# A change to a kernel

A Trainium2 kernel in raw Bass. Each change is traced through the code before it is run; then its result is given, and at the end why.

## The inputs

The reference program's inputs, by name, type and shape:

~~~text
L0_attn_hidden_states: float32 [1, 2048, 1024]
L0_attn_wq: float32 [1024, 1024]
L0_attn_bq: float32 [1024]
L0_attn_wk: float32 [1024, 1024]
L0_attn_bk: float32 [1024]
L0_attn_wv: float32 [1024, 1024]
L0_attn_bv: float32 [1024]
L0_attn_wl: float32 [1024, 1024]
L0_attn_bl: float32 [1024]
L0_ffn_w1: float32 [2752, 1024]
L0_ffn_w2: float32 [2752, 1024]
L0_ffn_w3: float32 [1024, 2752]
~~~

## The kernel

This version passes the check below. Parts that the changes do not touch are left out, as marked.

~~~python
from contextlib import ExitStack
import numpy as np
import concourse.bass as bass
from concourse import mybir
F32 = mybir.dt.float32
F16 = mybir.dt.float16
I32 = mybir.dt.int32
I8 = mybir.dt.int8
ALU = mybir.AluOpType
ACT = mybir.ActivationFunctionType
AX = mybir.AxisListType
P = 128
QUAD = 32
BANK = 512
# ... lines 15 to 18 left out
BLOCK = 64
# ... lines 20 to 26 left out
def strict_compare(bound):
# ... lines 28 to 30 left out
    for k in range(2000):
# ... lines 32 to 34 left out
        if best is None or off < best[0]:
# ... lines 36 to 46 left out
class Count:
    def __init__(self, sem):
        self.sem, self.base, self.off = sem, 0, 0
    def at(self, base):
        self.base, self.off = base, 0
    def mark(self, ins):
        self.off += 1
        return ins.then_inc(self.sem, 1)
    def wait(self, eng):
        eng.wait_ge(self.sem, self.base + self.off)
def layer(nc, x, wq, bq, wk, bk, wv, bv, w1, w2, w3, out):
    TOK, E = x.shape[-2:]
    FF = w1.shape[0]
    HD = QUAD
    HEADS = E // HD
    C = E // P
    T = TOK // P
    SB = TOK // BANK
    ST_BLOCK = BANK // P
    FT = FF // P
    REST = FF - FT * P
    NB = E // BLOCK
    HALVES = E // BANK
    GROUP = 2
# ... lines 71 to 74 left out
    with ExitStack() as whole:
        def sem(name):
            return whole.enter_context(nc.semaphore(name))
        def keep(name, shape, dt=F32):
            return whole.enter_context(nc.sbuf_tensor(name, shape, dt))
        bank = whole.enter_context(nc.psum_tensor("bank", [P, 8, BANK], F32))
# ... lines 81 to 96 left out
        row_max = keep("row_max", [P, QUAD])
        row_sum = keep("row_sum", [P, QUAD])
        inv_sum = keep("inv_sum", [P, QUAD])
# ... lines 100 to 124 left out
def attention(nc, g):
    C, T, E, NB, FT, REST, HEADS, HD, ST_BLOCK = (g[k] for k in "C T E NB FT REST HEADS HD ST_BLOCK".split())
    bank, ident, sem = g["bank"], g["ident"], g["sem"]
# ... lines 128 to 136 left out
    with ExitStack() as mine:
        def sb(name, shape, dt=F32):
            return mine.enter_context(nc.sbuf_tensor(name, shape, dt))
        wT_hi = sb("wT_hi", [P, 3, C, E], F16)
        wT_lo = sb("wT_lo", [P, 3, C, E], F16)
        lo_sum = sb("lo_sum", [P, 2])
        def words(par, m):
            return w12T[:, par, m].rearrange("p i c s -> p (i c s)").bitcast(F32)
        GROUPS = 6
        scales = sb("scales", [P, 2, GROUPS])
# ... lines 147 to 150 left out
        bias = sb("bias", [P, 3, E])
        x_nat = sb("x_nat", [P, 2, E])
        xT_hi = sb("xT_hi", [P, 2, C, P], F16)
        xT_lo = sb("xT_lo", [P, 2, C, P], F16)
        qT = sb("qT", [P, QUAD // 2, HEADS, 2])
# ... lines 156 to 181 left out
        held = sem("held")
# ... lines 183 to 186 left out
        def moments(dve, rows, part, mv, ve, ready, scale=1.0):
            for h in range(2):
                last = nc.vector.bn_stats(part[:, h], rows[:, h * BANK:(h + 1) * BANK])
            seq.mark(last)
            seq.wait(dve)
            dve.sem_inc(held, 1)
            seq.mark(nc.vector.bn_aggr(mv[:], part[:].rearrange("p h s -> p (h s)")))
# ... lines 194 to 205 left out
        def turn(rows, done, to=TURN):
            for h in range(2):
                for c in range(4 * h, 4 * h + 4):
                    last = nc.tensor.transpose(bank[:, to + h, (c % 4) * P:(c % 4 + 1) * P], rows[:, c * P:(c + 1) * P], ident[:])
                last.then_inc(done, 1)
        def split_hi(act, n, hi, turned, hi_done, at=TURN):
            for h in range(2):
                act.wait_ge(turned, 2 * n + h + 1)
                nc.scalar.activation(hi[:, 4 * h:4 * h + 4].rearrange("p c s -> p (c s)"), bank[:, at + h],
                                     ACT.Copy, scale=X_SCALE).then_inc(hi_done, 1)
# ... lines 216 to 221 left out
        SLOTS = 3
        PAIRS = C // 2
# ... lines 224 to 228 left out
        LO_SQUARES = 6
        TOPS = 7
        X_TURN = GROUPS * PAIRS % SLOTS * 2
        def pair_of(n):
            g, i = divmod(n, PAIRS)
            m, half = divmod(g, 2)
            return g, m, (slice(None), m, slice(2 * i, 2 * i + 2), slice(half * BANK, half * BANK + BANK))
        def pair_banks(n):
            return bank[:, n % SLOTS * 2:n % SLOTS * 2 + 2]
        with (nc.sbuf_tensor("w_raw1", [P, C, E], F32) as w_raw1, nc.sbuf_tensor("w_raw2", [P, C - 2, E], F32) as w_raw2,
# ... lines 239 to 249 left out
            def wait_part(eng, g, j):
                eng.wait_ge(w_in[g // 2][g % 2 * GROUP_PARTS + j], 16 if g < 4 else 16 * (P // QUAD))
            @block.sync
            def _(sp):
# ... lines 254 to 257 left out
                by_dim = w_qkv[2].rearrange("(h t a) e -> t a h e", h=HEADS, a=P // QUAD)
                for k in range(LOADS):
                    for a in (0, 2, 1, 3):
                        sp.dma_start(raw_rows(2, k)[a * QUAD:(a + 1) * QUAD], by_dim[k, a]).then_inc(w_in[2][k], 16)
# ... lines 262 to 264 left out
                for m in (2, 0, 1):
                    to = bias[:, m] if m < 2 else qT[:].rearrange("p t h u -> p (t h u)")
                    sp.dma_start(to, b_qkv[m].rearrange("(o n) -> o n", o=1).to_broadcast([P, E])).then_inc(bias_in[m // 2], 16)
            @block.gpsimd
            def _(pool):
# ... lines 270 to 281 left out
                nc.gpsimd.tensor_copy(bias[:, 2].rearrange("p (d h) -> p h d", h=HEADS),
                                      qT[:].rearrange("p t h u -> p (t h u)").rearrange("p (h d) -> p h d", d=HD)).then_inc(bias_turned, 1)
# ... lines 284 to 340 left out
            def _(act):
# ... lines 342 to 348 left out
                for n in range(GROUPS * PAIRS):
# ... lines 350 to 356 left out
                    nc.scalar.activation(wT_hi[dst], pair_banks(n), ACT.Copy, scale=w_scale[:, g:g + 1]).then_inc(w_hi_done, 1)
                split_hi(act, 0, xT_hi[:, 0], x_turned, x_hi_done, X_TURN)
            @block.tensor
            def _(pe):
                def square_lo(n):
                    _, m, (_, _, cs, cols) = pair_of(n)
                    for c in range(cs.start, cs.stop):
                        for at in range(cols.start, cols.stop, P):
                            lo = wT_lo[:, m, c, at:at + P]
                            end = n == GROUPS * PAIRS - 1 and c + 1 == cs.stop and at + P == cols.stop
                            done = nc.tensor.matmul(bank[:, LO_SQUARES, 0:P], lo, lo, start=n == 0 and c == 0 and at == 0, stop=end)
                    if n == GROUPS * PAIRS - 1:
                        done.then_inc(lo_looked, 1)
# ... lines 370 to 377 left out
                for n in range(GROUPS * PAIRS):
# ... lines 379 to 382 left out
                    for c in range(2):
                        for j in range(GROUP_PARTS):
                            if i == 0 and c == 0:
                                wait_part(pe, g, j)
                            last = nc.tensor.transpose(pair_banks(n)[:, c, j * P:(j + 1) * P],
                                                       raw_rows(m, g % 2 * GROUP_PARTS + j)[:, (2 * i + c) * P:(2 * i + c + 1) * P], ident[:])
                    last.then_inc(w_turned, 1)
# ... lines 390 to 393 left out
                    if n == 1:
                        spread_row(0)
                    if i == 3 and g + 1 < GROUPS:
                        turn_top(g + 1)
                    if i == 0 and g > 0:
                        spread_row(g)
                pe.wait_ge(w_lo_done, GROUPS * PAIRS - SLOTS + 1)
                pe.wait_ge(normed, 1)
                turn(x_nat[:, 0], x_turned, X_TURN)
                for n in range(GROUPS * PAIRS - SLOTS, GROUPS * PAIRS):
                    pe.wait_ge(w_lo_done, n + 1)
                    square_lo(n)
                pe.wait_ge(lo_sum_ready, 1)
                nc.tensor.matmul(bank[0:1, TOPS, 0:1], lo_sum[:, 0:1], ones[:, 0:1], start=True, stop=True).then_inc(lo_added, 1)
        qkv = sb("qkv", [P, E])
        codes2 = sb("codes2", [P, E])
        x_res = sb("x_res", [P, E])
        x2_hi = sb("x2_hi", [P, C, P], F16)
        x2_lo = sb("x2_lo", [P, C, P], F16)
        x2_half = sb("x2_half", [P, E], F16)
# ... lines 414 to 438 stand in the diff
        res_done = sem("res_done")
        x1_out = sem("x1_out")
        var2_ready = sem("var2_ready")
        rstd2_ready = sem("rstd2_ready")
        normed2 = sem("normed2")
        x2_turned = sem("x2_turned")
        x2_hi_done = sem("x2_hi_done")
        x2_lo_done = sem("x2_lo_done")
        x2_out = sem("x2_out")
        ff_in = [sem("ff_in0"), sem("ff_in1")]
        absmax_done = sem("absmax_done")
        code_in = [sem(f"code_in{v}") for v in range(EARLY)]
        first_inv = sem("first_inv")
        first_divided = sem("first_divided")
        level_sign = sem("level_sign")
        level_ready = sem("level_ready")
        level_added = sem("level_added")
        codes = [words(0, 0), words(0, 1), codes2[:]]
        ratio, level = words(1, 0), words(1, 1)
        STEP_LEVELS = 3
# ... lines 459 to 463 left out
        scores = mixing.rearrange("p (t h) -> p t h", h=HEADS)
        context = mixing.rearrange("p (t d) -> p t d", d=HD)
        last_mixing = bank[:, 6:8].rearrange("p b n -> p (b n)")
        def scores_of(n):
            return last_mixing.rearrange("p (t h) -> p t h", h=HEADS) if isinstance(n, int) and n == T else scores
        def context_of(n):
            return last_mixing.rearrange("p (t d) -> p t d", d=HD) if isinstance(n, int) and n == T else context
        quadrants = [slice(a * QUAD, (a + 1) * QUAD) for a in range(P // QUAD)]
        HALF = QUAD // 2
        LOOP = (T - 4) // 2
        MARKS = 8
        MIX_FROM = 40
# ... lines 476 to 479 left out
        def first_steps(step):
            step(0, 0, None, attend=False, end=False)
            step(1, 1, None, end=False)
        def middle_steps(eng, step, feed):
            with eng.Fori(0, LOOP) as it:
                for u in range(2):
                    step(it * 2 + 2 + u, u, it)
            last_steps(step, feed)
        def last_steps(step, feed):
            step(T - 2, 0, None, ahead=feed)
# ... lines 490 to 497 left out
        FIRST_LOOKS = 4
        assert 3 * (FT + 1) == 3 * FIRST_LOOKS + 9 * LOOP and REST
        def looks(n, u, it):
            if it is not None:
                places = [u * IN_LOOP[0] + k for k in range(IN_LOOP[u])]
                return [(it * 3 + (2 * FIRST_LOOKS + q) // 3, (2 * FIRST_LOOKS + q) % 3, it * 9 + 2 * FIRST_LOOKS + q, P, q % 2,
                         it * (5, 4)[q % 2] + FIRST_LOOKS + q // 2 + 1, 1 + (q == 0)) for q in places]
            if n < 2:
                return [(j // 3, j % 3, j, P, j % 2, j // 2 + 1, 1) for j in range(FIRST_LOOKS * n, FIRST_LOOKS * (n + 1))]
            first = 2 * FIRST_LOOKS + 9 * LOOP
            return [(j // 3, j % 3, j, P if j < 3 * FT else REST, (j + 1 - first) % 2,
                     (5, 4)[(j + 1 - first) % 2] * LOOP + FIRST_LOOKS + (j - first) // 2 + 1, 1)
                    for j in range(first, first + FIRST_LOOKS)] if n == T - 2 else []
        def turn_high2(eng, n):
            eng.wait_ge(x2_out, 32 * (n + 1))
            eng.wait_ge(x2_hi_done, n + 1)
            eng.sem_inc(held, 1)
            eng.dma_start_transpose(x2_hi[:], x2_half[:]).then_inc(x2_turned, 16)
        def turn_low2(eng, n):
            eng.wait_ge(x2_lo_done, n + 1)
            eng.sem_inc(held, 1)
            eng.dma_start_transpose(x2_lo[:], x2_low).then_inc(x2_turned, 16)
        def store_x2(eng, n):
            eng.wait_ge(x2_turned, 32 * (n + 1))
            eng.sem_inc(held, 1)
            for dram, part in ((x2_hi_dram, x2_hi), (x2_lo_dram, x2_lo)):
                eng.dma_start(dram[bass.ds(n * P, P), :], part[:].rearrange("p c s -> p (c s)")).then_inc(x2_out, 16)
        def sync(sp, feed):
            def load_ff(tile, m, j, rows, slot, times, behind):
                first = tile * P
                sp.wait_ge(absmax_done, j + behind)
                if m == 2:
                    sp.sem_inc(held, 1)
                if m < 2:
                    sp.dma_start(ff_raw[0:rows, slot], (w1, w2)[m][bass.ds(first, rows), :]).then_inc(ff_in[slot], 16)
                else:
                    sp.dma_start(ff_raw[:, slot, 0:C * rows].rearrange("p (t h) -> p t h", t=C),
                                 w3.rearrange("(t p) h -> p t h", p=P)[:, :, bass.ds(first, rows)]).then_inc(ff_in[slot], 16)
            def step(n, u, it, project=True, normalize=True, attend=True, end=True, feed=None, ahead=None):
                todo = looks(n, u, it)
                for look in todo[:2]:
                    load_ff(*look)
                if end:
# ... lines 541 to 543 left out
                if normalize and not (it is None and n + 2 >= T):
                    sp.wait_ge(x_turned, 2 * n + 2)
                    load_x(sp, n + 2, u)
                if feed:
                    sp.wait_ge(projected, 6 * n + 2)
# ... lines 549 to 554 left out
                if end:
                    sp.wait_ge(x2_turned, 32 * (n - 1))
                    sp.sem_inc(held, 1)
                for look in todo[4:]:
                    load_ff(*look)
                if end and attend:
                    load_res(sp, n - 1)
                if feed:
                    store_x2(sp, n - 2)
                    sp.wait_ge(projected, 6 * n + 4)
                    next(feed)
                if it is None and n == 0:
# ... lines 567 to 571 left out
            def tail(feed):
                sp.wait_ge(projected, 6 * T)
# ... lines 574 to 579 left out
                sp.sem_inc(held, 1)
# ... lines 581 to 586 left out
            sp.sem_inc(x2_out, 32)
# ... lines 588 to 590 left out
        def gpsimd(pool, feed):
            def step(n, u, it, project=True, normalize=True, attend=True, end=True, feed=None, ahead=None):
                if feed:
                    next(feed)
                if end:
# ... lines 596 to 598 left out
                if end:
                    inv_std2(n - 2)
                if attend:
# ... lines 602 to 604 left out
                if end:
                    low2(n - 2)
                if attend:
# ... lines 608 to 610 left out
                if attend:
# ... lines 612 to 614 left out
                if ahead:
                    next(ahead)
# ... lines 617 to 629 left out
                        pool.wait_ge(level_added, adds_before(at))
                    nc.gpsimd.tensor_tensor(codes[v], codes[v], level, ALU.add).then_inc(level_added, 1)
            def residual(n):
                pool.wait_ge(ctx_ready, n + 1)
                pool.wait_ge(res_in, 16 * (n + 1))
                rows = x_res[:].rearrange("p (h u d) -> p h u d", u=2, d=HD)
                nc.gpsimd.tensor_tensor(rows, rows, flipped[:].rearrange("p (h d u) -> p h u d", d=HD, u=2), ALU.add).then_inc(res_done, 1)
            def inv_std2(n):
                pool.wait_ge(var2_ready, n + 1)
                nc.gpsimd.tensor_tensor(rstd2[:], var_eps2[:], power[:, 0:1], ALU.pow).then_inc(rstd2_ready, 1)
            def low2(n):
                pool.wait_ge(x2_hi_done, n + 1)
                nc.gpsimd.tensor_tensor(x2_low, x_res[:], x2_half[:], ALU.subtract).then_inc(x2_lo_done, 1)
            def tail(feed):
                residual(T - 2)
                next(feed)
                inv_std2(T - 2)
                next(feed)
                low2(T - 2)
                next(feed)
                residual(T - 1)
# ... lines 651 to 657 stand in the diff
                i = 2 * m + h
                cols = slice(h * BANK, (h + 1) * BANK)
                if m > 0 and h == 0:
                    dve.wait_ge((None, q_ready, k_ready)[m], n + 1)
                if m == 0 and h == 0 and not (it is None and n == 0):
                    dve.wait_ge(v_ready, n)
                dve.wait_ge(projected, 6 * n + i + 1)
                nc.vector.scalar_tensor_tensor(qkv[:, cols], bank[:, (6 * u + i) % PROJ_RING], un_scale[:, i:i + 1],
                                               bias[:, m, cols], ALU.mult, ALU.add).then_inc(evacuated, 1)
            def look_at(tile, m, j, rows, slot, times, behind):
                dve.wait_ge(ff_in[slot], 16 * times)
                if m < 2:
                    part, blocks = slice(0, rows), NB
                else:
                    part, blocks = slice(0, P), C * rows // BLOCK
                if rows == P:
                    to = absmax[:].rearrange("p t m b -> p (t m b)")[:, bass.ds(j * NB, NB)]
                else:
                    to = absmax[part, tile, m, 0:NB] if m < 2 else absmax[:, tile, m, 0::P // rows]
                nc.vector.tensor_reduce(to, ff_raw[part, slot, 0:blocks * BLOCK].rearrange("p (b e) -> p b e", e=BLOCK),
                                        AX.X, ALU.max, apply_absolute_value=True).then_inc(absmax_done, 1)
            def step(n, u, it, project=True, normalize=True, attend=True, end=True, feed=None, ahead=None):
                todo = looks(n, u, it)
# ... lines 681 to 683 left out
                if it is not None:
                    seq.at(before_loop + it * (2 * MARKS) + u * MARKS)
                if attend:
                    evacuate(n - 1, 1 - u, it, 2, 1)
# ... lines 688 to 691 left out
                if normalize:
                    norm_stats(dve, n + 1, 1 - u, (n + 1) // 2 + 1 if it is None else it + 2 + u)
                if end:
                    moments2(n - 2)
                if normalize and not attend:
                    norm_apply(dve, n + 1, 1 - u)
                    look()
                if project:
                    evacuate(n, u, it, 0, 0)
                if attend:
                    center(n, 0)
                if feed:
                    next(feed)
                if normalize and attend:
                    norm_apply(dve, n + 1, 1 - u)
                look()
                if attend:
                    flip_probs(n, 0, end)
                if end:
                    norm2(n - 2)
                if attend:
                    center(n, 1)
                if project:
                    evacuate(n, u, it, 0, 1)
                if feed:
                    next(feed)
                if normalize:
                    split_lo(dve, n + 1, xT_lo[:, 1 - u], xT_hi[:, 1 - u], x_hi_done, x_lo_done)
                if attend:
# ... lines 721 to 728 stand in the diff
                    next(feed)
                if attend:
                    sum_rows()
                look()
                if project:
                    evacuate(n, u, it, 1, 0)
                look()
                if ahead:
                    dve.wait_ge(absmax_done, 3 * FT + 3 + 2)
                    next(ahead)
                if attend:
                    weigh(n - 1, 0)
                if project:
                    evacuate(n, u, it, 1, 1)
                    dve.wait_ge(evacuated, 6 * n + 4)
                    nc.vector.transpose(kT[:].rearrange("p t h u -> p h t u"),
                                        qkv[:].rearrange("p (h d) -> p h d", d=HD)).then_inc(k_ready, 1)
                if project:
                    evacuate(n, u, it, 2, 0)
                if feed:
                    next(feed)
                if attend:
# ... lines 751 to 753 left out
                if it is None and n == 0:
                    invert_first()
                if ahead:
                    next(ahead)
                if it is not None:
# ... lines 759 to 767 left out
            def weigh(n, half):
                part = slice(half * HALF, (half + 1) * HALF)
                dve.wait_ge(context_done, 2 * n + half + 1)
                seq.wait(dve)
                nc.vector.tensor_tensor(probs[:].rearrange("p t h -> p (t h)").rearrange("p (d t u) -> p t d u", t=QUAD, u=2)[:, part],
                                        context_of(n + 1 if isinstance(n, int) else n)[:, part].rearrange("p t (d u) -> p t d u", u=2),
                                        inv_sum[:, part].unsqueeze(2).unsqueeze(3).to_broadcast([P, HALF, HD // 2, 2]),
                                        ALU.mult).then_inc(ctx_read, 1)
            def flip_context(n):
                dve.wait_ge(ctx_read, 2 * n + 2)
                nc.vector.transpose(flipped[:].rearrange("p (h d u) -> p d h u", d=HD, u=2),
                                    probs[:].rearrange("p t h -> p (t h)").rearrange("p (d t u) -> p d u t", t=QUAD, u=2)).then_inc(ctx_ready, 1)
            def turn_v(n):
                dve.wait_ge(evacuated, 6 * n)
                nc.vector.transpose(vT[:].rearrange("p t d u -> p d t u"),
                                    qkv[:].rearrange("p (d h) -> p d h", h=HEADS)).then_inc(v_ready, 1)
# ... lines 784 to 786 left out
            def center(n, half):
                part = slice(half * HALF, (half + 1) * HALF)
                dve.wait_ge(scores_done, 2 * n + half - 1)
                seq.mark(nc.vector.tensor_reduce(row_max[:, part], scores_of(n)[:, part], AX.X, ALU.max))
                seq.wait(dve)
                nc.vector.tensor_tensor(probs[:, part], scores_of(n)[:, part], row_max[:, part].unsqueeze(2).to_broadcast([P, HALF, HEADS]),
                                        ALU.subtract).then_inc(centered, 1)
# ... lines 794 to 798 left out
            def flip_probs(n, half, end):
                part = slice(half * HALF, (half + 1) * HALF)
                dve.wait_ge(exp_done, 2 * n + half - 1)
                if end and half == 0:
                    dve.wait_ge(res_done, n - 1)
                nc.vector.transpose(flipped[:].rearrange("p (t h) -> p t h", h=HEADS)[:, part], probs[:, part]).then_inc(p_ready, 1)
# ... lines 805 to 816 left out
                next(feed)
                center(T, 1)
                next(feed)
                flip_probs(T, 1, True)
                sum_rows()
                next(feed)
                weigh(T - 1, 0)
                next(feed)
                weigh(T - 1, 1)
                flip_context(T - 1)
                next(feed)
                moments2(T - 1)
                next(feed)
                norm2(T - 1)
                next(feed)
            before_loop = GROUPS * 4 + 3 + 2 + 6
            dve.sem_inc(absmax_done, 2)
            dve.wait_ge(consts_set, 6 + LEVELS)
            seq.at(GROUPS * 4 + 3)
            dve.wait_ge(bias_in[0], 32)
# ... lines 837 to 853 stand in the diff
                    split_hi(act, n + 1, xT_hi[:, 1 - u], x_turned, x_hi_done)
                if attend:
                    exponential(n, 1)
                if end:
# ... lines 858 to 877 stand in the diff
                if k == 0:
                    act.wait_ge(first_divided, v + 1)
                if adds_before(at) > 0:
                    act.wait_ge(level_added, adds_before(at))
                nc.scalar.activation(level, ratio, ACT.Sign, scale=COMPARE[k][0], bias=compare_bias[:, k:k + 1]).then_inc(level_sign, 1)
                act.wait_ge(level_sign, at + 1)
                nc.scalar.activation(codes[v] if k == 0 else level, level, ACT.Copy, scale=HALF_STEP[k]).then_inc(level_ready, 1)
            def exponential(n, half):
# ... lines 886 to 903 stand in the diff
                    act.wait_ge(x2_turned, 32 * n)
                nc.scalar.activation(x2_half[:], x_res[:], ACT.Copy).then_inc(x2_hi_done, 1)
            def tail(feed):
# ... lines 907 to 923 stand in the diff
                        next(halfway)
                    to = bank[:, (6 * u + i) % PROJ_RING]
                    cols = slice(h * BANK, (h + 1) * BANK)
                    if not (it is None and n == 0 and i < PROJ_RING):
                        pe.wait_ge(evacuated, 6 * n + i + 1 - PROJ_RING)
                    passes = []
                    for c in range(C):
                        passes.append((xT_hi[:, u, c], wT_hi[:, m, c, cols]))
                        if with_lo:
                            passes.append((xT_hi[:, u, c], wT_lo[:, m, c, cols]))
                        passes.append((xT_lo[:, u, c], wT_hi[:, m, c, cols]))
                    for j, (x, w) in enumerate(passes):
# ... lines 936 to 961 stand in the diff
                for t in range(first, last):
# ... lines 963 to 973 stand in the diff
                for t in range(first, last):
                    half = t // HALF
# ... lines 976 to 991 stand in the diff
                step(n, u, it, with_lo=True, **parts)
            def whole_program(step):
                feed = feed_program(pe)
                first_steps(step)
                middle_steps(pe, step, feed)
                tail(feed)
                for _ in feed:
                    pass
            pe.wait_ge(lo_known, 1)
            has_lo = pe.value_load(lo_sum[0:1, 1:2].bitcast(I32))
            with pe.If(has_lo == 0):
                whole_program(step)
            with pe.Else():
                whole_program(step_with_lo)
        shared = {"ff_raw": ff_raw, "x1_out": x1_out, "x2_out": x2_out, "projected": projected, "evacuated": evacuated, "ctx_read": ctx_read,
                  "x2_turned": x2_turned, "x2_hi_done": x2_hi_done, "x2_lo_done": x2_lo_done, "x2_half": x2_half, "x2_low": x2_low,
                  "x_nat": x_nat, "codes": codes, "level_added": level_added}
        return sync, gpsimd, vector, scalar, tensor, shared
def feed_forward(nc, g):
    C, T, E, NB, FT, REST, SB, HALVES, GROUP, ST_BLOCK = (g[k] for k in "C T E NB FT REST SB HALVES GROUP ST_BLOCK".split())
    bank, ident, sem = g["bank"], g["ident"], g["sem"]
    absmax, compare_bias, power = (g[k] for k in "absmax compare_bias power".split())
    w12T, shared = g["w12T"], g["shared"]
    projected, evacuated, ctx_read, codes, level_added = (shared[k] for k in "projected evacuated ctx_read codes level_added".split())
# ... lines 1016 to 1024 left out
    SLOTS = 3
    ROUNDS = (FT + 1) // GROUP
    UNIT = ((0, 0), (1, 0), (0, 1), (1, 1), (2, 0), (2, 1), (0, 2), (1, 2), (0, 3))
# ... lines 1028 to 1030 left out
    with ExitStack() as mine:
        def sb(name, shape, dt=F32):
            return mine.enter_context(nc.sbuf_tensor(name, shape, dt))
        inv_absmax = sb("inv_absmax", [P, FT + 1, 3, NB])
        w_nat = sb("w_nat", [P, SLOTS, E])
        half = sb("half", [P, 2, E], F16)
        signs = sb("signs", [P, SIGN_RING, E], I8)
        step_part = sb("step_part", [P, E])
        w3T_hi = sb("w3T_hi", [P, 2, E], F16)
        w3T_lo = sb("w3T_lo", [P, 2, E], F16)
        hT_hi = sb("hT_hi", [P, 2, SB * BANK], F16)
        hidden = sb("hidden", [P, 2, BANK])
        hT_lo = sb("hT_lo", [P, 2, SB * BANK], F16)
        x2T = sb("x2T", [P, T, 2, C, P], F16)
        acc = sb("acc", [P, T, E])
        w12T_hi, w12T_lo = w12T[:, :, :, 0], w12T[:, :, :, 1]
        x2T_hi, x2T_lo = x2T[:, :, 0], x2T[:, :, 1]
        def early_half(v, i):
            if v == 2:
                return half[:, i]
# ... lines 1051 to 1069 left out
        held = sem("held3")
        sign_set = sem("sign_set")
        sign_used = sem("sign_used")
# ... lines 1073 to 1097 left out
        def per_block(table, r, v, size):
            m, ahead = UNIT[v]
            rows, cols = rows_of(m, size)
            if size == P:
                part = table[:].rearrange("p t m b -> p (t m b)")[:, bass.ds((r * 2 + ahead) * (3 * NB) + m * NB, NB)]
            else:
                part = table[0:rows, r * 2 + ahead, m, 0:NB] if m < 2 else table[:, r * 2 + ahead, m, 0::P // size]
            return part.unsqueeze(2).to_broadcast([rows, cols // BLOCK, BLOCK])
# ... lines 1106 to 1134 left out
        def sync(sp):
            def load(r, v, size):
                m, ahead = UNIT[v]
                rows, cols = rows_of(m, size)
                unit, slot = r * 6 + v, v % SLOTS
                first = (r * 2 + ahead) * P
                if v >= SLOTS:
                    sp.wait_ge(half_lo_done, unit - SLOTS + 1)
                    sp.sem_inc(held, 1)
                if m < 2:
                    sp.dma_start(w_nat[0:rows, slot], (w1, w2)[m][bass.ds(first, rows), :]).then_inc(w_in[slot], 16)
                else:
                    sp.dma_start(w_nat[:, slot, 0:cols].rearrange("p (t h) -> p t h", t=C),
                                 w3.rearrange("(t p) h -> p t h", p=P)[:, :, bass.ds(first, size)]).then_inc(w_in[slot], 16)
            def turn(r, v, size, halves=(0, 1)):
                m, ahead = UNIT[v]
                rows, par, unit = rows_of(m, size)[0], ahead % 2, r * 6 + v
                if m < 2:
                    if v >= AHEAD:
                        sp.wait_ge(hidden_done[1], (r * 2 + ahead - 2) * 2 + 3)
                        sp.sem_inc(held, 1)
                    first = size if m == 1 and size < P else 0
                    to = [w[:, par, 0 if first else m, :, first:first + size] for w in (w12T_hi, w12T_lo)]
                else:
                    for h in range(HALVES):
                        sp.wait_ge(down_read[h], r * T + 3)
                        sp.sem_inc(held, 1)
                    to = [w[:, par].rearrange("p (c s) -> p c s", s=P) for w in (w3T_hi, w3T_lo)]
                for i in halves:
                    sp.wait_ge((half_hi_done, half_lo_done)[i], unit + 1)
                    sp.sem_inc(held, 1)
                    if m == 2 and size == REST:
                        sp.wait_ge(rest_zero, 1)
                    sp.dma_start_transpose(to[i], half[0:rows, i]).then_inc(w_ready, 16)
            def body(r, sizes, opening=False):
                for w in range(WINDOWS):
# ... lines 1171 to 1176 left out
                    elif w + 1 == WINDOWS and sizes[3]:
# ... lines 1178 to 1184 left out
            def load_acc(first, last):
                sp.wait_ge(x1_out, 16 * T)
                sp.wait_ge(x2_turned, 32 * T)
                for b in range(first, last):
                    tiles = slice(b * ST_BLOCK, (b + 1) * ST_BLOCK)
                    sp.dma_start(acc[:, tiles], x1_dram.rearrange("(t p) e -> p t e", p=P)[:, tiles]).then_inc(acc_in[b], 16)
            def load_tokens(b, count=ST_BLOCK):
                tiles = slice(b * ST_BLOCK, b * ST_BLOCK + count)
                sp.wait_ge(x2_out, 32 * (b * ST_BLOCK + count + 1))
                for part, dram in ((x2T_hi, x2_hi_dram), (x2T_lo, x2_lo_dram)):
                    sp.dma_start(part[:, tiles].rearrange("p t c s -> p t (c s)"),
                                 dram.rearrange("(t p) f -> p t f", p=P)[:, tiles]).then_inc(x2_in[b], 16)
            def turn_early(v):
                m, ahead = UNIT[v]
                for i in range(2):
# ... lines 1200 to 1202 left out
                    sp.dma_start_transpose(w12T[:, ahead, m, i], early_half(v, i)).then_inc(early_ready[v] if v < 2 else w_ready, 16)
# ... lines 1204 to 1208 left out
            sp.sem_inc(w_ready, 64)
            for slot in range(SLOTS):
                sp.sem_inc(w_in[slot], 16)
# ... lines 1212 to 1239 left out
        def gpsimd(pool):
            def divide(r, v, size):
# ... lines 1242 to 1245 left out
                part = w_nat[0:rows, slot, 0:cols].rearrange("p (b e) -> p b e", e=BLOCK)
                nc.gpsimd.tensor_tensor(part, part, per_block(inv_absmax, r, v, size), ALU.mult).then_inc(divided, 1)
            def step_apart(r, v, size):
# ... lines 1249 to 1252 left out
                pool.sem_inc(held, 1)
                nc.gpsimd.tensor_scalar(step_part[0:rows, 0:cols], w_nat[0:rows, slot, 0:cols], float(BOUNDS[APART]),
                                        2 * HALF_STEP[APART], ALU.is_gt, ALU.mult).then_inc(stepped, 1)
            def times_absmax(r, v, size):
# ... lines 1257 to 1263 left out
                part = w_nat[0:rows, v % SLOTS, 0:cols].rearrange("p (b e) -> p b e", e=BLOCK)
                nc.gpsimd.tensor_tensor(part, part, per_block(absmax, r, v, size), ALU.mult).then_inc(rounded, 1)
            def low_half(r, v, size):
                pool.wait_ge(half_hi_done, r * 6 + v + 1)
                if UNIT[v][0] == 2 and size == REST:
                    rest = half[:, 1].rearrange("p (t i h) -> p t i h", t=C, i=2)[:, :, 1]
                    nc.gpsimd.memset(rest, 0.0).then_inc(rest_zero, 1)
                nc.gpsimd.tensor_tensor(part_of(half, v, size, 1), codes_of(v, size), part_of(half, v, size, 0),
                                        ALU.subtract).then_inc(half_lo_done, 1)
            def hidden_lo(r, p, sb_, rows):
                tile, par = r * 2 + p, sb_ % 2
                cols = slice(sb_ * BANK, (sb_ + 1) * BANK)
# ... lines 1276 to 1317 left out
            def early_times(v):
                pool.wait_ge(level_added, (v + 1) * (LEVELS - 1))
                pool.wait_ge(first_set, v + 1)
                part = codes[v].rearrange("p (b e) -> p b e", e=BLOCK)
                nc.gpsimd.tensor_tensor(part, part, first_scaled[:, v].unsqueeze(2).to_broadcast([P, NB, BLOCK]), ALU.mult).then_inc(rounded, 1)
# ... lines 1323 to 1325 left out
            pool.sem_inc(summed, 2)
            pool.sem_inc(rounded, 1)
            pool.sem_inc(divided, EARLY)
            pool.sem_inc(stepped, EARLY)
            pool.sem_inc(step_added, EARLY)
# ... lines 1331 to 1352 left out
        def scalar(act):
# ... lines 1354 to 1363 left out
            def early_high(v):
                act.wait_ge(rounded, v + 2)
                nc.scalar.activation(early_half(v, 0), codes[v], ACT.Copy).then_inc(half_hi_done, 1)
            def high_half(r, v, size):
# ... lines 1368 to 1370 left out
                if UNIT[v][0] == 2 and size == REST:
                    codes = codes_of(v, size).unsqueeze(2).to_broadcast([P, C, 2, REST])
                    nc.scalar.activation(half[:, 0].rearrange("p (t i h) -> p t i h", t=C, i=2), codes, ACT.Copy).then_inc(half_hi_done, 1)
                else:
                    nc.scalar.activation(part_of(half, v, size, 0), codes_of(v, size), ACT.Copy).then_inc(half_hi_done, 1)
# ... lines 1376 to 1383 left out
            def hidden_hi(r, p, sb_, rows):
                tile, par = r * 2 + p, sb_ % 2
                act.wait_ge(hidden_done[par], tile * 2 + sb_ // 2 + 2)
                cols = slice(sb_ * BANK, (sb_ + 1) * BANK)
                nc.scalar.activation(hT_hi[0:rows, p, cols], hidden[0:rows, par], ACT.Copy).then_inc(h_hi_done, 1)
                if rows == REST:
                    nc.scalar.activation(hT_lo[REST:2 * REST, p, cols], hidden[0:rows, par], ACT.Copy).then_inc(h_doubled, 1)
            def drain(r, st, rows):
# ... lines 1392 to 1397 left out
                nc.scalar.activation(hidden[:, st % 2], down_bank(st, 1), ACT.Copy,
# ... lines 1399 to 1422 left out
                        silu(r, w // 2, w % 2 * 2, sizes[w // 2])
                        if turn:
                            high_half(r, v - 1, turn)
                        compare(r, portion(steps, 2, 4), sizes)
                        hidden_hi(r, w // 2, w % 2 * 2, sizes[w // 2])
                        compare(r, portion(steps, 3, 4), sizes)
                        silu(r, w // 2, w % 2 * 2 + 1, sizes[w // 2])
                        continue
                    tiles = T // 2
                    for i in range(tiles):
                        compare(r, portion(steps, i, tiles), sizes)
                        if w == 4 and i == 1:
                            hidden_hi(r, 1, SB - 1, sizes[1])
                        drain(r, (w - 4) * tiles + i, sizes[1])
                        if i == tiles // 2 - 1 and turn:
                            high_half(r, v - 1, turn)
            opening_steps = steps_of(0, FULL)
            early_high(0)
            early_high(1)
            yield
            act.wait_ge(inv_ready, 1)
            for m in range(3):
                last = nc.scalar.activation(absmax[:, :, m], absmax[:, :, m], ACT.Copy, scale=w_scale[:, m:m + 1])
            last.then_inc(scaled, 1)
            compare(0, opening_steps[0:1], FULL)
            early_high(2)
            compare(0, opening_steps[1:4], FULL)
            yield
            compare(0, opening_steps[4:6], FULL)
            yield
            compare(0, opening_steps[6:7], FULL)
            yield
            silu(0, 0, 0, P)
            silu(0, 0, 1, P)
            compare(0, opening_steps[7:11], FULL)
            hidden_hi(0, 0, 0, P)
            compare(0, opening_steps[11:14], FULL)
            yield
            hidden_hi(0, 0, 1, P)
            compare(0, opening_steps[14:], FULL)
            yield
            rounds(act, body)
        def vector(dve):
            V = nc.vector
            def sum_steps(r, steps, sizes):
                for v, k in steps:
                    rows, cols = rows_of(UNIT[v][0], size_of(v, sizes))
                    unit = r * 6 + v
                    total = bank[0:rows, SUM:SUM + 2].rearrange("p b n -> p (b n)")[:, 0:cols]
                    dve.wait_ge(sign_set, unit * STEPS + k + 1)
                    part = signs[0:rows, ring(v, k), 0:cols]
# ... lines 1474 to 1478 left out
                    if k == 0:
                        V.tensor_scalar(to, part, HALF_STEP[SUMMED[0]], -HALF_STEP[APART], ALU.mult, ALU.add).then_inc(sign_used, 1)
                    else:
                        V.scalar_tensor_tensor(to, part, HALF_STEP[SUMMED[k]], total, ALU.mult, ALU.add).then_inc(sign_used, 1)
# ... lines 1483 to 1490 left out
            def then(ins):
                seq.mark(ins)
# ... lines 1493 to 1500 left out
            def invert(first, last):
                tiles = slice(first, last)
# ... lines 1503 to 1552 left out
            for i in range(2):
                dve.sem_inc(hidden_done[i], 1)
                dve.sem_inc(h_lo_done[i], 1)
                dve.sem_inc(down_read[i], 3)
            dve.sem_inc(sign_used, SIGN_RING + EARLY * STEPS)
            dve.sem_inc(sign_set, EARLY * STEPS)
# ... lines 1559 to 1590 left out
        def tensor(pe):
            def gate_up(r, p, sb_, rows, part=(0, 1), opening=False, slot=None):
                tile, par = r * 2 + p, sb_ % 2
                toks = slice(sb_ * ST_BLOCK, (sb_ + 1) * ST_BLOCK)
# ... lines 1595 to 1603 left out
                else:
                    products = tuple(((0, GATE, gate_done, P), (1, UP, up_done, P))[m] for m in part)
                for m, to, done, outs in products:
# ... lines 1607 to 1617 left out
                    for c in range(C):
                        hi, lo = w12T_hi[:, p, m, c, 0:outs], w12T_lo[:, p, m, c, 0:outs]
                        passes = ((hi, x2T_hi), (hi, x2T_lo), (lo, x2T_hi))
                        for i, (w, x) in enumerate(passes):
                            last = nc.tensor.matmul(dst, w, x[:, toks, c], start=c == 0 and i == 0, stop=c == C - 1 and i == 2)
                            if c == C - 1 and i == 2:
                                last.then_inc(done, 1)
                            if slot is not None:
                                attend_last(slot + 3 * c + i)
            def down(r, st, rows):
                toks = slice(st * P, (st + 1) * P)
# ... lines 1629 to 1635 left out
                for h in range(HALVES):
                    cols = slice(h * BANK, (h + 1) * BANK)
                    if st >= 3:
                        pe.wait_ge(down_read[h], r * T + st + 1)
                    elif st == 0:
                        pe.wait_ge(down_read[h], r * T + 3)
                    for p in range(GROUP):
                        k = slice(0, rows[p])
                        dst = down_bank(st, h)
                        if rows[p] == REST:
                            nc.tensor.matmul(dst, hT_lo[:, p, toks], w3T_hi[:, p, cols], start=p == 0, stop=False)
                            last = nc.tensor.matmul(dst, hT_hi[:, p, toks], w3T_lo[:, p, cols], start=False, stop=p == GROUP - 1)
# ... lines 1648 to 1650 left out
                        last = nc.tensor.matmul(dst, hT_lo[k, p, toks], w3T_hi[k, p, cols], start=False, stop=p == GROUP - 1)
                    last.then_inc(down_done[h], 1)
# ... lines 1653 to 1689 left out
~~~

## The check

Each version is built for the chip and then run in the instruction-level simulator with its race detector on. The run must end, and the outputs must be finite and agree with the reference within bounds. A version can fail by a data race, a semaphore race, a deadlock, NaN or inf, wrong values, a read of memory that it has not written, or a refusal by the build. The simulator fills memory that was never written with NaN and refuses most reads of bytes that still belong to an earlier tile. The race detector takes semaphore waits and drains, with what follows from them, as order. Queue order serves between TensorE's matmuls and transposes, except in the row-tile case below; on another engine it does not order a compute instruction's write after an earlier compute instruction's read, whatever the distance. It also counts as data races, when nothing orders them, two engines on one PSUM bank and 32-partition quadrant, reads included; two matmuls from different row tiles of one tiling mode into one bank and quadrant; and two Pool instructions in which different Q7 cores both read or both write the same 16 partitions, the cores being counted from each operand's start partition. A wait on an engine's compute instruction covers its earlier compute instructions. Most reads of SBUF or PSUM bytes last written under another tensor's name are refused, padding included.

## Change 1, to the kernel above

~~~diff
--- before.py
+++ after.py
@@ -414,25 +414,21 @@
         x2_low = x_res[:].bitcast(F16)[:, 0:E]
         kT = sb("kT", [P, QUAD // 2, HEADS, 2])
         vT = sb("vT", [P, QUAD // 2, HD, 2])
-        diag = sb("diag", [P, QUAD, P])
         probs = sb("probs", [P, QUAD, HEADS])
         flipped = sb("flipped", [P, E])
         ff_raw = sb("ff_raw", [P, 2, E])
         stats2 = sb("stats2", [P, 2, 6])
         norm2_row = sb("norm2_row", [P, 4])
         mean_var2, var_eps2, rstd2 = norm2_row[:, 0:2], norm2_row[:, 2:3], norm2_row[:, 3:4]
-        diag_zero = sem("diag_zero")
         projected = sem("projected")
         evacuated = sem("evacuated")
         q_ready = sem("q_ready")
-        q_placed = sem("q_placed")
         k_ready = sem("k_ready")
         v_ready = sem("v_ready")
         scores_done = sem("scores_done")
         centered = sem("centered")
         exp_done = sem("exp_done")
         p_ready = sem("p_ready")
-        p_placed = sem("p_placed")
         context_done = sem("context_done")
         ctx_read = sem("ctx_read")
         ctx_ready = sem("ctx_ready")
@@ -651,7 +647,6 @@
                 inv_std2(T - 1)
                 low2(T - 1)
             pool.wait_ge(w_turned, GROUPS * PAIRS)
-            pool.memset(diag[:], 0.0).then_inc(diag_zero, 1)
             straight_steps(step, tail, feed)
         def vector(dve, feed):
             def evacuate(n, u, it, m, h):
@@ -721,8 +716,6 @@
                     flip_probs(n, 1, end)
                 if project:
                     dve.wait_ge(evacuated, 6 * n + 2)
-                    if not (it is None and n == 0):
-                        dve.wait_ge(q_placed, 2 * n)
                     nc.vector.transpose(qT[:].rearrange("p t h u -> p h t u"),
                                         qkv[:].rearrange("p (h d) -> p h d", d=HD)).then_inc(q_ready, 1)
                 if feed:
@@ -837,17 +830,10 @@
             dve.wait_ge(bias_turned, 1)
             all_steps(dve, step, tail, feed)
         def scalar(act, feed):
-            def place(half, compact, done):
-                part = slice(half * HALF, (half + 1) * HALF)
-                for rows in quadrants:
-                    last = nc.scalar.activation(diag[rows, part, rows].rearrange("p (t u) h -> p t u h", u=2),
-                                                compact[rows, half * HALF // 2:(half + 1) * HALF // 2], ACT.Copy)
-                last.then_inc(done, 1)
             def step(n, u, it, project=True, normalize=True, attend=True, end=True, feed=None, ahead=None):
                 if attend:
                     make_level(n, 0)
                     exponential(n, 0)
-                    place_probs(n, 0, end)
                 if feed:
                     next(feed)
                 if normalize:
@@ -858,20 +844,14 @@
                     halve2(n - 2)
                 if end and not feed:
                     turn_high2(act, n - 2)
-                if attend:
-                    place_probs(n, 1, end)
                 if end and not feed:
                     turn_low2(act, n - 2)
                 if attend:
                     make_level(n, 1)
-                if project:
-                    place_q(n, 0, attend)
                 if end and not feed:
                     store_x2(act, n - 2)
                 if attend:
                     make_level(n, 2)
-                if project:
-                    place_q(n, 1, attend)
             def make_level(n, i):
                 at = (n - 1) * STEP_LEVELS + i
                 v, k = divmod(at, LEVELS)
@@ -886,18 +866,6 @@
                 act.wait_ge(centered, 2 * n + half - 1)
                 flat = probs[:, half * HALF:(half + 1) * HALF].rearrange("p t h -> p (t h)")
                 nc.scalar.activation(flat, flat, ACT.Exp, scale=float(1 / np.sqrt(np.float32(HD)))).then_inc(exp_done, 1)
-            def place_probs(n, half, end):
-                act.wait_ge(p_ready, 2 * n + half - 1)
-                act.wait_ge(scores_done, 2 * n + half - 1)
-                place(half, flipped[:].rearrange("p (t u h) -> p t u h", u=2, h=HEADS), p_placed)
-            def place_q(n, half, attend):
-                if half == 0:
-                    act.wait_ge(q_ready, n + 1)
-                if attend:
-                    act.wait_ge(context_done, 2 * n + half - 1)
-                else:
-                    act.wait_ge(diag_zero, 1)
-                place(half, qT[:].rearrange("p t h u -> p t u h"), q_placed)
             def halve2(n):
                 act.wait_ge(normed2, n + 1)
                 if not (isinstance(n, int) and n == 0):
@@ -907,17 +875,15 @@
                 next(feed)
                 exponential(T, 0)
                 halve2(T - 2)
-                place_probs(T, 0, True)
                 next(feed)
                 exponential(T, 1)
                 next(feed)
-                place_probs(T, 1, True)
                 next(feed)
                 halve2(T - 1)
                 next(feed)
             straight_steps(step, tail, feed)
         def tensor(pe, feed_program):
-            def project_one(n, u, it, m, with_lo, between=None, share=(0, 2), halfway=None):
+            def project_one(n, u, it, m, with_lo, halfway=None):
                 for h in range(2):
                     i = 2 * m + h
                     if h == 1 and halfway:
@@ -936,26 +902,21 @@
                         ins = nc.tensor.matmul(to, x, w, start=j == 0, stop=j == len(passes) - 1)
                         if j == len(passes) - 1:
                             ins.then_inc(projected, 1)
-                        slot, slots = h * len(passes) + j, 2 * len(passes)
-                        if between and share[0] * slots <= 2 * slot < share[1] * slots:
-                            between((2 * slot - share[0] * slots) * HALF // slots, (2 * slot + 2 - share[0] * slots) * HALF // slots)
             def step(n, u, it, project=True, normalize=True, attend=True, end=True, feed=None, ahead=None,
                          with_lo=False):
-                def score(first, last):
-                    score_part(n, end, first, last)
-                def mix(first, last):
-                    mix_part(n, first, last)
-                def mix_second(first, last):
-                    mix_part(n, HALF + first, HALF + last)
                 if project:
                     pe.wait_ge(x_lo_done, 2 * n + 2)
-                    project_one(n, u, it, 0, with_lo, score if attend else None, (0, 2))
+                    if attend:
+                        score_part(n, end, 0, QUAD)
+                    project_one(n, u, it, 0, with_lo)
                 if normalize:
                     pe.wait_ge(normed, n + 2)
                     turn(x_nat[:, 1 - u], x_turned)
                 if project:
-                    project_one(n, u, it, 1, with_lo, mix if attend else None, (1, 2))
-                    project_one(n, u, it, 2, with_lo, mix_second if attend else None, (0, 1), ahead)
+                    project_one(n, u, it, 1, with_lo)
+                    if attend:
+                        mix_part(n, 0, QUAD)
+                    project_one(n, u, it, 2, with_lo, ahead)
                 if ahead:
                     next(ahead)
             def score_part(n, end, first, last):
@@ -963,11 +924,14 @@
                     half = t // HALF
                     if t == 0:
                         pe.wait_ge(k_ready, n)
-                    if t % HALF == 0:
-                        pe.wait_ge(q_placed, 2 * n + half - 1)
+                    if t == 0:
+                        pe.wait_ge(q_ready, n)
                     if t % HALF == 0 and end and scores_of(n) is scores:
                         pe.wait_ge(ctx_read, 2 * n + half - 3)
-                    ins = nc.tensor.matmul(scores_of(n)[:, t], diag[:, t], kT[:, t // 2, :, t % 2], start=True, stop=True)
+                    if t % HALF == 0:
+                        pe.sem_inc(held, 1)
+                    for rows in quadrants:
+                        ins = nc.tensor.matmul(scores_of(n)[rows, t], qT[rows, t // 2, :, t % 2], kT[rows, t // 2, :, t % 2], start=True, stop=True)
                     if t % HALF == HALF - 1:
                         ins.then_inc(scores_done, 1)
             def mix_part(n, first, last):
@@ -976,16 +940,21 @@
                     if t == 0:
                         pe.wait_ge(v_ready, n)
                     if t % HALF == 0:
-                        pe.wait_ge(p_placed, 2 * n + half - 1)
-                    ins = nc.tensor.matmul(context_of(n)[:, t], diag[:, t], vT[:, t // 2, :, t % 2], start=True, stop=True)
+                        pe.wait_ge(p_ready, 2 * n + half - 1)
+                        pe.wait_ge(centered, 2 * n + half - 1)
+                    if t % HALF == 0:
+                        pe.sem_inc(held, 1)
+                    for rows in quadrants:
+                        ins = nc.tensor.matmul(context_of(n)[rows, t], flipped[rows, t * HEADS:(t + 1) * HEADS], vT[rows, t // 2, :, t % 2],
+                                               start=True, stop=True)
                     if t % HALF == HALF - 1:
                         ins.then_inc(context_done, 1)
             def tail(feed):
                 def attend_last(slot):
-                    if slot < QUAD:
-                        score_part(T, True, slot, slot + 1)
-                    elif MIX_FROM <= slot < MIX_FROM + QUAD:
-                        mix_part(T, slot - MIX_FROM, slot - MIX_FROM + 1)
+                    if slot == 0:
+                        score_part(T, True, 0, QUAD)
+                    elif slot == MIX_FROM:
+                        mix_part(T, 0, QUAD)
                 next(feed)
                 feed.send(attend_last)
             def step_with_lo(n, u, it, **parts):
~~~

### Trace

1. Hunks in order.
 - Allocations: `diag` (32·128·4 = 16 KiB per partition) and semaphores `diag_zero`, `q_placed`, `p_placed` go.
 - Pool: the memset of `diag` goes.
 - DVE: the `q_placed` wait before the `qT` transpose goes.
 - ACT: `place`, `place_probs`, `place_q` and their calls go.
 - PE `project_one`: loses `between` and `share`.
 - PE `step`: all scores run before projection 0, and all mixing between projections 1 and 2.
 - `score_part`/`mix_part`: four 32×32 matmuls per `t` read `qT`/`flipped` directly, with changed waits and `held` increments.
 - Tail: `attend_last` runs whole parts at slots 0 and 40.

2. Arithmetic. `E` = 1024 (two bn_stats halves of 512), so `HEADS` = 32, `HD` = 32, `C` = 8. The old copy put `qT[rows, t//2, :, t%2]` into `diag[rows, t, rows]`, with zeros elsewhere. The block product on `rows` is thus `qT[rows].T @ kT[rows]`, exactly the new matmul. For probabilities, `"p (t u h) -> p t u h"` gives column `t*HEADS + h`, the new slice `flipped[rows, t * HEADS:(t + 1) * HEADS]`. At t=0, 17, 31 the `qT` indices are (0,0), (8,1), (15,1). The values agree.

3. Legality. K = M = N = 32, fp32 operands in SBUF, output fp32 in PSUM. Operands start at 0, 32, 64, 96, so the tile is (32a, 32a). The Trainium skill's TensorE page allows those starts and ties the row tile to the SBUF start and the column tile to the PSUM start. The scores' stationary operand has element step 2, still one partition-free pattern. An output is 32 columns inside one bank.

4. Do different row tiles meet in one bank and quadrant? Row tile `a` writes only quadrant `a`, in scores and in context alike, so a later score over an older context comes from the same row tile. Each matmul has `start=True, stop=True`; the clear covers one bank and quadrant, and no group accumulates there. Projection groups are now closed around the scores, and the tail's gate groups use other banks. The single `then_inc` sits on row tile 3; the skill's TensorE page says matmuls complete in program order across tiles, so the increment covers the other three.

5. `qT` write after read. With `q_placed` gone, what keeps DVE in step n from overwriting `qT` while PE reads tile n-1? DVE's `center(n, 1)` stands earlier in the step, with `dve.wait_ge(scores_done, 2 * n + half - 1)` = 2n. Two score increments per step make 2n the last read of tile n-1. Step 1: wait 2, both halves of `score_part(1)`. Step 0 has no scores; there `qT` held the loaded bias, and `dve.wait_ge(bias_turned, 1)` covers Pool's read.

6. `qT` read after write. PE waits `k_ready` n and `q_ready` n. `q_ready` rises once per tile, so n means tile n-1: 1 at step 1, T at the tail. `kT` is likewise overwritten only after `center(n, 1)`. Closed.

7. `flipped`. PE waits `p_ready` 2n+half-1: step 1 asks 1 then 2, the two `flip_probs`. `flip_context(n-1)` overwrites all of `flipped`; it waits `ctx_read` 2(n-1)+2 = 2n, whose increments come from `weigh` after `context_done` up to 2n. So every PE read is done. The next `flip_probs(n+1, 0)` waits `res_done` n, Pool's read of the flipped context.

8. PSUM between PE and DVE. Half 0 is 16·32 = 512 floats, one bank; half 1 is the next. Mixing half h waits `p_ready` and `centered` 2n+h-1. The `centered` increment is on the subtraction, the last read of that half's scores. DVE's `center(n, 1)` may still read the other bank: no conflict. `weigh` half 0 reads after `context_done` 2n-1 while PE fills the other bank. Scores of n+1 wait `ctx_read` 2n-1 and 2n. Step 1 has no predecessor and skips this.

9. DVE hazards that the removed wait could have ordered. `center(n, 0)` writes `probs`, read by the previous `flip_context`. Inside `center`, `seq.mark` on the reduction and `seq.wait(dve)` stand before the write; that wait covers earlier DVE instructions. `weigh` has its own `seq.wait(dve)` after `sum_rows`. Closed without `q_placed`.

10. Deadlock in the steps. PE now needs `ctx_read` 2n-2 before projection 0. This comes from `weigh(n-2, 1)`, whose call is in left-out lines; its context comes from PE step n-1, already issued. DVE's `k_ready` n needs projections 6(n-1)+4, also earlier on PE. Before mixing, PE needs `p_ready` 2n. DVE passes `evacuate(n, 0, 0)` and `evacuate(n, 0, 1)` on the way, both from projection 0, which PE has finished; `norm_apply` needs no mixing. DVE waits for the context only in `weigh`, after `flip_probs(n, 1)`. No cycle in the printed order.

11. Tail. The old code reached `t` = 0 at slot 0 and at slot 40, and each `t` once, so both new branches fire once. Mixing half 1 moves from slot 56 to 40. Could DVE before `flip_probs(T, 1)` wait for the first up product? The hidden product would also need `silu`. Old ACT had `place_probs(T, 1)` ahead of the last `next(feed)` calls. Counting one `next(feed)` in the step and two before it in the tail besides `next` after `exponential(T, 1)`, four yields precede it; `silu(0, 0, 0, P)` is in the fifth chunk. So the old order already had DVE's flip before `silu`, and DVE cannot depend on it earlier. Now `exponential(T, 1)` still precedes that chunk. DVE's own feed chunks are left out.

12. The tail's banks 6:8. Half 1 scores move from slot 16 to 0. Attention's earlier users of those banks, such as weight squares or turned x, are behind `lo_known` or `x_lo_done` 2(T-1)+2, which PE waited for in step T-1. The definitions of `TURN` and `mixing` are left out.

13. Memory shift. Without `diag`, `probs`, `flipped` and `ff_raw` move 16 KiB down, over raw weights if the space is reused. `probs` and `flipped` are first written after scores, behind all PE raw reads. Counted from `qkv` at the base of `w_raw1`, `ff_raw` moves from 50–58 to 34–42 KiB, within `w_raw2` (32–56), which it overlapped before at a part read later. Its load waits `absmax_done`, raised after DVE's first phase. Exact placement is not printed. All new reads are of bytes written under the same name.

14. Semaphores and parameters. `held` is only incremented in printed code. `project_one(n, u, it, 2, with_lo, ahead)` puts `ahead` into `halfway`. No printed line still names `diag`, `place` or the removed semaphores. ACT's remaining work keeps its own waits (`centered`, `x_turned`, `normed2`, `level_added`).

15. Weighing: no fault follows from the printed lines. The riskiest new access is PE's direct read of `qT` against DVE's rewrite, closed by `center(n, 1)` waiting `scores_done` 2n; next is `flipped`, closed by `context_done` through `weigh`. Left-out tail chunks and the shifted addresses are the remaining doubt. Forecast: it passes.

Verdict before the run: it passes the check (chance of passing: 77 in 100).

### Result

The version failed with a data race.

~~~text
RaceCondition: Single-core race (core 0)
WRITE(signs) without proper synchronization with prior op READ(wT_hi) which is PE instruction #5717, but this WRITE is only synchronized with PE instructions through #5711.
Prior Instruction I-8560 :  PE Matmult out=[dt.float32@bank_set:[[4096, 128], [1, 512]]] in=[dt.float16@wT_hi_set+10240:[[24576, 128], [1, 512]], dt.float16@xT_lo_set+1280:[[2048, 128], [1, 128]]] start_tensor_calc=False stop_tensor_calc=False tile_size=(128, 128) tile_position=(0, 0) 
Current Instruction I-5336 : ACT Activation wait:S[sign_used]>=43 out=[dt.int8@signs_set:[[6144, 128], [1, 1024]]] in=[dt.float32@w_nat_set:[[3072, 128], [1, 1024]], dt.float32@compare_bias_set:[[15, 128], [1, 1]], 1.0002254247665405, 0] func=ActivationFunctionType.Sign  update:S[sign_set]++1
~~~

## Trying a fix

The write is ACT's first `compare` after the early units: `sign_used` 43 matches `signs` slot 0 and `w_nat` slot 0. The read is a PE projection of `wT_hi`. Element 10240 is 8192 + 2048, so `m` = 1, `c` = 2, `h` = 0; `xT_lo` element 1280 gives `u` = 1, `c` = 2. So `signs` reuses part of `wT_hi` while step T-1 still runs projection 1. ACT issues this compare in the `next(feed)` that opens its tail. Formerly `place_q(T-1, 1)` stood in front and waited for `context_done` 2T-2, behind projection 1. Deleting `place_q` removed that wait; the remaining `exponential(T, 0)` comes too late. A repair must put ACT behind projection 1. The same wait at the start of the tail also covers `early_high(2)` writing `half`, allocated just before `signs`.

~~~diff
--- before.py
+++ after.py
@@ -873,4 +873,5 @@
                 nc.scalar.activation(x2_half[:], x_res[:], ACT.Copy).then_inc(x2_hi_done, 1)
             def tail(feed):
+                act.wait_ge(context_done, 2 * T - 2)
                 next(feed)
                 exponential(T, 0)
~~~

In PE step T-1, `mix_part` follows both halves of projection 1, so `context_done` 2T-2 covers every `wT_hi` read with `m` = 1. The mixing needs only ACT's `exponential(T-1, 1)`, already issued, so no cycle appears; the old ACT waited for the same count. Later `context_done` increments follow on PE. Chunks after `exponential(T, 0)` are behind the last scores, hence all projections. Left-out feed lines and moved addresses could hide a second fault. Chance of passing: 83 in 100.

The patched version passed the check.

The run confirms that the wait closes the race and that no second fault shows; the patched version was not run on a chip. It cures the fault. It orders slightly more than the race needs, since ACT also waits for the mixing of step T-1, as before the change. "needs only ACT's `exponential(T-1, 1)`" is unproven: DVE passes `next(feed)` on the way, and its chunks are left out. ACT's chunk count also rests on left-out lines.

## Why change 1 failed

The Trainium skill's architecture page gives the rule: engines run in parallel, and unsynchronized access to the same memory is a real hazard. Before the change, `place_q`'s wait for the context, signalled while projection 2 ran, fenced ACT's later feed-forward writes. The compare's own `sign_used` wait is likely met by the preset `SIGN_RING + EARLY * STEPS` and does not order ACT behind projection 1 of step T-1. A chip could overwrite weights before they are read; not run.

The trace in hindsight. Step 14 went wrong: "ACT's remaining work keeps its own waits". It listed `centered`, `x_turned`, `normed2` and `level_added`, but never the feed-forward instructions that ACT runs through `next(feed)`, which relied on program order behind `place_q`.

Step 11 counted ACT's chunks, but only to look for a deadlock around `silu`; it passed over the first compare in the second chunk. Step 13 examined the address shift only for attention's tensors.

The printed code shows `signs` as a separate feed-forward allocation, a generator that starts calling `compare` during attention's tail, and `exponential(T, 0)` only after that `next(feed)`. Listing what ACT still waits for between the end of its step T-1 and the first write of `signs` would have shown only `inv_ready`, whose signal is in left-out lines, and the waits inside the left-out `compare`; nothing printed puts them after projection 1. Step 4 did look across the stages in PSUM ("the tail's gate groups use other banks"); SBUF needed the same.

To carry over. When a change removes an engine's block of work together with its semaphore waits, check every later write on that engine, including another stage's interleaved work, that may reuse bytes whose readers those waits had covered.
